# A change to a kernel

A Trainium2 kernel in Tile. Each change is traced through the code before it is run; then its result is given, and at the end why.

## The inputs

From the reference program:

~~~python
kernel_name = 'mk_seq_preln_d1_jaxref_r8_923712'
_drawn_inputs = setup_inputs
def setup_inputs(seed: int=0):
    np.random.seed(seed)
    _w = jnp.asarray
    def _L0_attn_setup():
        import jax, jax.numpy as jnp
        import numpy as np
        D_MODEL = 128
        D_STATE = 16
        D_CONV = 4
        EXPAND = 2
        D_INNER = EXPAND * D_MODEL
        DT_RANK = (D_MODEL + 15) // 16
        BATCH = 2
        SEQLEN = 256
        key = jax.random.key(seed)
        ks = jax.random.split(key, 8)
        s = lambda k, shape, scale: jax.random.normal(k, shape, dtype=jnp.float32) * scale
        return {'x': s(ks[0], (BATCH, SEQLEN, D_MODEL), 1.0), 'W_in': s(ks[1], (D_MODEL, 2 * D_INNER), D_MODEL ** (-0.5)), 'conv_w': s(ks[2], (D_INNER, 1, D_CONV), 0.3), 'conv_b': jnp.zeros((D_INNER,), dtype=jnp.float32), 'W_x': s(ks[3], (D_INNER, DT_RANK + 2 * D_STATE), D_INNER ** (-0.5)), 'W_dt': s(ks[4], (DT_RANK, D_INNER), 2.0 * DT_RANK ** (-0.5)), 'b_dt': s(ks[5], (D_INNER,), 0.1), 'A_log': jnp.log(jnp.tile(jnp.arange(1, D_STATE + 1, dtype=jnp.float32), (D_INNER, 1))), 'D': jnp.ones((D_INNER,), dtype=jnp.float32), 'W_out': s(ks[6], (D_INNER, D_MODEL), D_INNER ** (-0.5))}
    _L0_attn_in = _L0_attn_setup()
    def _L0_ffn_setup():
        import jax, jax.numpy as jnp
        import numpy as np
        B, T, C = (4, 256, 128)
        E, FF, TOPK = (8, 256, 2)
        key = jax.random.key(seed)
        k1, k2, k3, k4 = jax.random.split(key, 4)
        s_in = 1.0 / np.sqrt(C)
        s_ff = 1.0 / np.sqrt(FF)
        return {'x': jax.random.normal(k1, (B, T, C), dtype=jnp.float32), 'gate_w': jax.random.normal(k2, (E, C), dtype=jnp.float32) * s_in, 'w1': jax.random.normal(k3, (E, FF, C), dtype=jnp.float32) * s_in, 'w2': jax.random.normal(k4, (E, C, FF), dtype=jnp.float32) * s_ff}
    _L0_ffn_in = _L0_ffn_setup()
    _d = {'L0_attn_x': _L0_attn_in['x'], 'L0_attn_W_in': _L0_attn_in['W_in'], 'L0_attn_conv_w': _L0_attn_in['conv_w'], 'L0_attn_conv_b': _L0_attn_in['conv_b'], 'L0_attn_W_x': _L0_attn_in['W_x'], 'L0_attn_W_dt': _L0_attn_in['W_dt'], 'L0_attn_b_dt': _L0_attn_in['b_dt'], 'L0_attn_A_log': _L0_attn_in['A_log'], 'L0_attn_D': _L0_attn_in['D'], 'L0_attn_W_out': _L0_attn_in['W_out'], 'L0_ffn_gate_w': _L0_ffn_in['gate_w'], 'L0_ffn_w1': _L0_ffn_in['w1'], 'L0_ffn_w2': _L0_ffn_in['w2']}
    _x0 = _d['L0_attn_x']
    _d['L0_attn_x'] = jax.random.normal(jax.random.fold_in(jax.random.key(seed), 1), (32, 256, 128), dtype=_x0.dtype)
    del _x0
    return _d
def setup_inputs(seed=0):
    import zlib
    import numpy as np
    out = dict(_drawn_inputs(seed))
    spreads = {'L0_attn_conv_b': (0.0, 0.1), 'L0_attn_D': (1.0, 0.2)}
    factors = {'L0_attn_b_dt': 3.332}
    for name, (base, spread) in spreads.items():
        noise = np.random.default_rng([zlib.crc32(name.encode()), seed]).standard_normal(out[name].shape)
        drawn = base * np.exp(spread * noise) if base else spread * noise
        out[name] = jnp.asarray(drawn.astype(out[name].dtype))
    for name, factor in factors.items():
        out[name] = (out[name] * factor).astype(out[name].dtype)
    return out
~~~

## The kernel

This version passes the check below. Lines that stand in the diff are not repeated here, as marked.

~~~python
from contextlib import ExitStack
import concourse.bass as bass
import concourse.tile as tile
from concourse import mybir
# ... lines 5 to 10 stand in the diff
P = 128
BPT = 2
L = 256
TOK = BPT * L
Q = TOK // P
DI = 256
DC = DI // P
NS = 16
NP = NS // 2
RK = 8
KC = 4
PADL = 4
E = 8
FF = 256
# ... lines 25 to 38 stand in the diff
    tc: tile.TileContext,
    x: bass.AP,
    w_in: bass.AP,
    conv_w: bass.AP,
    conv_b: bass.AP,
    w_x: bass.AP,
    w_dt: bass.AP,
    b_dt: bass.AP,
    a_log: bass.AP,
    d_skip: bass.AP,
    w_out: bass.AP,
    gate_t: bass.AP,
    w1_t: bass.AP,
    w2_t: bass.AP,
    out: bass.AP,
):
    nc = tc.nc
    NT = x.shape[0] // TOK
    PSUM = bass.MemoryType.PSUM
    DRAM = bass.MemoryType.DRAM
    cp = ctx.enter_context(tc.tile_pool(name="const", bufs=1))
    pw = ctx.enter_context(tc.tile_pool(name="pw", bufs=2))
    ps_y = ctx.enter_context(tc.tile_pool(name="ps_y", bufs=1, space=PSUM))
    ps_u = ctx.enter_context(tc.tile_pool(name="ps_u", bufs=1, space=PSUM))
    ps_d = ctx.enter_context(tc.tile_pool(name="ps_d", bufs=1, space=PSUM))
    ps_w = ctx.enter_context(tc.tile_pool(name="ps_w", bufs=4, space=PSUM))
# ... lines 65 to 284 stand in the diff
            y = d["y"] = ps_y.tile([P, Q, P], F32, tag="y", name=f"y_{i}_{c}")
# ... lines 286 to 302 stand in the diff
                    start=False,
# ... lines 304 to 322 stand in the diff
                    po[:, q, :],
                    d["yt", c][:, q * P : (q + 1) * P],
                    wo_sb[:, c, :],
# ... lines 326 to 383 stand in the diff
                    pe[:, q, :],
                    hs[:, f, q * P : (q + 1) * P],
                    w2_sb[:, e, f, :],
# ... lines 387 to 394 stand in the diff
                )
            nc.gpsimd.tensor_tensor(x2, x2, sc, ALU.add)
        else:
            for q in range(Q):
# ... lines 399 to 479 stand in the diff
    L0_attn_conv_w,
    L0_attn_conv_b,
    L0_attn_W_x,
    L0_attn_W_dt,
    L0_attn_b_dt,
    L0_attn_A_log,
    L0_attn_D,
    L0_attn_W_out,
    L0_ffn_gate_w,
    L0_ffn_w1,
    L0_ffn_w2,
):
    import numpy as np
    import concourse.bacc as bacc
    from concourse.bass_utils import run_bass_kernel_spmd
    def per_channel(a):
        a = np.asarray(a)
        return np.moveaxis(a.reshape((DC, P) + a.shape[1:]), 0, 1)
    arrays = {
        "x": np.asarray(L0_attn_x).reshape(-1, P),
        "w_in": np.asarray(L0_attn_W_in),
        "conv_w": np.asarray(L0_attn_conv_w).reshape(DI, KC).T,
        "conv_b": per_channel(L0_attn_conv_b),
        "w_x": np.asarray(L0_attn_W_x),
        "w_dt": np.asarray(L0_attn_W_dt),
        "b_dt": np.asarray(L0_attn_b_dt).reshape(1, DI),
        "a_log": per_channel(L0_attn_A_log),
        "d_skip": per_channel(L0_attn_D),
        "w_out": np.asarray(L0_attn_W_out),
        "gate_t": np.asarray(L0_ffn_gate_w).T,
        "w1_t": np.transpose(np.asarray(L0_ffn_w1), (2, 0, 1)),
        "w2_t": np.transpose(np.asarray(L0_ffn_w2).reshape(E, P, FC, P), (3, 0, 2, 1)),
    }
    arrays = {f"in_{k}": np.ascontiguousarray(v) for k, v in arrays.items()}
    nc = bacc.Bacc("TRN2", target_bir_lowering=False, num_devices=1)
    args = [
        nc.dram_tensor(k, v.shape, mybir.dt.from_np(v.dtype), kind="ExternalInput").ap()
        for k, v in arrays.items()
    ]
    o = nc.dram_tensor("out", arrays["in_x"].shape, F32, kind="ExternalOutput").ap()
    with tile.TileContext(nc) as tc:
        mamba_moe_kernel(tc, *args, o)
    r = run_bass_kernel_spmd(nc, [arrays], core_ids=[0])
    return r.results[0]["out"].reshape(np.shape(L0_attn_x))
~~~

## The check

Each version is built for the chip and then run in the instruction-level simulator with its race detector on. The run must end, and the outputs must be finite and agree with the reference within bounds. A version can fail by a data race, a semaphore race, a deadlock, NaN or inf, wrong values, a read of memory that it has not written, or a refusal by the build. The simulator fills memory that was never written with NaN and refuses most reads of bytes that still belong to an earlier tile. Tile gives a tile its slot at its first write; tiles of one tag take their slots in the order in which the code first writes them, while other ready work may be reordered; a deadlock over slots is found when the kernel is built.

## Change 1, to the kernel above

~~~diff
--- before.py
+++ after.py
@@ -5,6 +5,7 @@
 from concourse.masks import make_identity
 from concourse._compat import with_exitstack
 F32 = mybir.dt.float32
+F32R = mybir.dt.float32r
 AF = mybir.ActivationFunctionType
 ALU = mybir.AluOpType
 AX = mybir.AxisListType
@@ -25,14 +26,23 @@
 FC = FF // P
 EPS = 1e-5
 STEPS = DC * NP
-BIG = 3.0e38
+DT0 = 2 * NS
+ONE = DT0 + RK
+HR = 64
+EXP_SET = "natural_log_exp_and_others"
 NDA = 9
 NB = 4
-NC_ = 5
-SILU_AT = 4
-EXP_AT = 10
-MOE_ACT = (1, 4, 6)
-NSMALL = 1.0e-38
+NC_ = 4
+NH = 3
+NHS = 8
+ON_ACT = (0, 1, 2, 7)
+T_YSUM, T_INPUT, T_SCAN = 0.0, 0.1, 0.55
+DECAYS_AT = {
+    0: -2.0, 1: -1.8, 2: -1.0, 3: -0.8, 4: 0.0, 5: 0.2, 6: 1.0, 7: 1.2, 8: 2.3,
+    9: 3.0, 10: 3.2, 11: 4.6, 12: 4.8, 13: 12.0, 14: 13.0, 15: 13.2,
+}
+IN_AT = (21.5, 22.5, 23.5, 24.3, 24.7, 25.3, 25.7, 26.5)
+OUT_AT = (26.7, 27.6, 28.6, 29.6, 30.6, 31.6, 32.6, 33.6)
 @with_exitstack
 def mamba_moe_kernel(
     ctx: ExitStack,
@@ -65,220 +75,266 @@
     dram = ctx.enter_context(tc.tile_pool(name="dram", bufs=2, space=DRAM))
     xq = x.rearrange("(n q p) d -> n p q d", q=Q, p=P)
     oq = out.rearrange("(n q p) d -> n p q d", q=Q, p=P)
-    def load_x(i, name):
-        t = pw.tile([P, Q, P], F32, tag="x", name=f"x_{name}{i}", bufs=3)
-        nc.sync.dma_start(out=t, in_=xq[i])
-        return t
-    x_first = load_x(0, "a")
-    w_in_sb = cp.tile([P, 2 * DI], F32, name="w_in_sb")
-    nc.sync.dma_start(out=w_in_sb, in_=w_in)
-    wc_sb = cp.tile([P, KC, DI], F32, name="wc_sb")
-    nc.sync.dma_start(out=wc_sb, in_=conv_w.unsqueeze(0).to_broadcast([P, KC, DI]))
-    DT0 = 2 * NS
-    NR = DT0 + RK + 1
-    wx_sb = cp.tile([P, DC, NR], F32, name="wx_sb")
-    nc.gpsimd.memset(wx_sb[:, :, NR - 1 :], 0.0)
-    wx_v = w_x.rearrange("(c p) n -> p c n", p=P)
-    nc.sync.dma_start(out=wx_sb[:, :, :DT0], in_=wx_v[:, :, RK:])
-    nc.sync.dma_start(out=wx_sb[:, :, DT0 : DT0 + RK], in_=wx_v[:, :, :RK])
+    ident = cp.tile([P, P], F32, name="ident")
+    cb_sb = cp.tile([P, DC], F32, name="cb_sb")
+    wx_sb = cp.tile([P, DC, HR], F32, name="wx_sb")
+    one_sb = cp.tile([P, 1], F32, name="one_sb")
     wdt_sb = cp.tile([P, DI], F32, name="wdt_sb")
-    nc.sync.dma_start(out=wdt_sb[DT0 : DT0 + RK, :], in_=w_dt)
-    nc.sync.dma_start(out=wdt_sb[DT0 + RK : NR, :], in_=b_dt)
-    cb_sb = cp.tile([P, DC], F32, name="cb_sb")
-    nc.scalar.dma_start(out=cb_sb, in_=conv_b)
-    dsk_sb = cp.tile([P, DC], F32, name="dsk_sb")
-    nc.scalar.dma_start(out=dsk_sb, in_=d_skip)
-    al_sb = cp.tile([P, DC, NS], F32, name="al_sb")
-    nc.scalar.dma_start(out=al_sb, in_=a_log)
+    a_sb = cp.tile([P, DC, NS], F32, name="a_sb")
+    dd_sb = cp.tile([P, DC, P], F32, name="dd_sb")
+    mhalf = cp.tile([P, Q], F32, name="mhalf")
+    before = cp.tile([P, E, E], F32, name="before")
     wo_sb = cp.tile([P, DC, P], F32, name="wo_sb")
-    nc.sync.dma_start(out=wo_sb, in_=w_out.rearrange("(c p) m -> p c m", p=P))
-    gt_sb = cp.tile([P, E], F32, name="gt_sb")
-    nc.sync.dma_start(out=gt_sb, in_=gate_t)
-    w1_sb = cp.tile([P, E, FF], F32, name="w1_sb")
-    nc.sync.dma_start(out=w1_sb, in_=w1_t)
     w2_sb = cp.tile([P, E, FC, P], F32, name="w2_sb")
-    nc.sync.dma_start(out=w2_sb, in_=w2_t)
-    ident = cp.tile([P, P], F32, name="ident")
-    make_identity(nc, ident)
-    mhalf = cp.tile([P, Q], F32, name="mhalf")
-    nc.gpsimd.memset(mhalf, -0.5)
-    before = cp.tile([P, E, E], F32, name="before")
-    nc.gpsimd.memset(before, 1.0)
-    nc.gpsimd.affine_select(
-        out=before,
-        in_=before,
-        compare_op=ALU.is_gt,
-        fill=0.0,
-        base=0,
-        pattern=[[1, E], [-1, E]],
-        channel_multiplier=0,
-    )
-    a_sb = cp.tile([P, DC, NS], F32, name="a_sb")
-    nc.scalar.activation(a_sb, al_sb, AF.Exp)
-    nc.vector.tensor_scalar_mul(a_sb, a_sb, -1.0)
-    nc.vector.tensor_mul(
-        wc_sb, wc_sb, w_in_sb[:, :DI].unsqueeze(1).to_broadcast([P, KC, DI])
-    )
-    dd_sb = cp.tile([P, DC, P], F32, name="dd_sb")
-    for c in range(DC):
-        nc.vector.tensor_scalar_mul(dd_sb[:, c, :], ident, dsk_sb[:, c : c + 1])
-    da_bufs = []
-    for k in range(NDA):
-        t = cp.tile([P, 2, BPT, L], F32, name=f"da_{k}", tag=f"da_{k}")
-        nc.gpsimd.memset(t[:, :, :, 0:1], 0.0)
-        da_bufs.append(t)
-    xt_bufs = []
-    for k in range(2):
-        t = cp.tile([P, BPT, PADL + L], F32, name=f"xt_{k}", tag=f"xt_{k}")
-        nc.gpsimd.memset(t[:, :, :PADL], 0.0)
-        xt_bufs.append(t)
+    wc_r = [cp.tile([P, KC, DI], F32R, name=f"wc_r{k}") for k in range(2)]
+    wr_r = [cp.tile([P, DI], F32R, name=f"wr_r{k}") for k in range(2)]
+    w1_r = [cp.tile([P, E, FF], F32R, name=f"w1_r{k}") for k in range(2)]
+    gt_r = [cp.tile([P, E], F32R, name=f"gt_r{k}") for k in range(2)]
+    xt1_r = [cp.tile([P, BPT, PADL + L], F32R, name=f"xt1_r{k}") for k in range(2)]
+    da_bufs = [cp.tile([P, 2, BPT, L], F32, name=f"da_{k}") for k in range(NDA)]
+    PARTS = ((0, 1), (1, 0), (0, 0))
+    def split(parts, src, eng=None):
+        (eng or nc.vector).tensor_copy(parts[0], src)
+        nc.vector.tensor_tensor(parts[1], src, parts[0].bitcast(F32), ALU.subtract)
     def flat(t):
         return t.rearrange("p a b -> p (a b)")
     def psw(name):
         return ps_w.tile([P, TOK], F32, tag="w", name=name)
-    def layernorm(src, name, eng):
-        st = pw.tile([P, Q, 6], F32, tag="st", name=f"st_{name}")
-        mv = pw.tile([P, Q, 2], F32, tag="mv", name=f"mv_{name}")
-        for q in range(Q):
-            nc.vector.bn_stats(st[:, q, :], src[:, q, :])
-        for q in range(Q):
-            nc.vector.bn_aggr(mv[:, q, :], st[:, q, :])
-        rs = pw.tile([P, Q], F32, tag="rs", name=f"rs_{name}")
-        ve = pw.tile([P, Q], F32, tag="ve", name=f"ve_{name}")
+    def big(name):
+        return pw.tile([P, DC, TOK], F32, tag="hs", name=name, bufs=NHS)
+    st = {}
+    todo = []
+    def at(time, piece):
+        todo.append((time, len(todo), piece))
+    def load_x(i, what):
+        t = pw.tile([P, Q, P], F32, tag="x", name=f"x{what}_{i}", bufs=2)
+        nc.sync.dma_start(out=t, in_=xq[i])
+        return t
+    def setup_first():
+        st[0] = {"x": load_x(0, "a")}
+        w_in_sb = big("w_in")[:, 0, :]
+        nc.sync.dma_start(out=w_in_sb, in_=w_in)
+        cwb = big("cwb").rearrange("p c (k d) -> p (c k) d", d=DI)
+        nc.scalar.dma_start(out=cwb, in_=conv_w.unsqueeze(0).to_broadcast([P, KC, DI]))
+        nc.scalar.dma_start(out=cb_sb, in_=conv_b)
+        nc.gpsimd.memset(wx_sb, 0.0)
+        wx_v = w_x.rearrange("(c p) n -> p c n", p=P)
+        nc.sync.dma_start(out=wx_sb[:, :, :DT0], in_=wx_v[:, :, RK:])
+        nc.sync.dma_start(out=wx_sb[:, :, DT0 : DT0 + RK], in_=wx_v[:, :, :RK])
+        for r in (DT0, HR + DT0):
+            nc.sync.dma_start(out=wdt_sb[r : r + RK, :], in_=w_dt)
+            nc.sync.dma_start(out=wdt_sb[r + RK : r + RK + 1, :], in_=b_dt)
+        al = pw.tile([P, DC, NS], F32, tag="sm0", name="al", bufs=1)
+        nc.scalar.dma_start(out=al, in_=a_log)
+        dsk = pw.tile([P, DC], F32, tag="sm1", name="dsk", bufs=1)
+        nc.scalar.dma_start(out=dsk, in_=d_skip)
+        nc.gpsimd.memset(mhalf, -0.5)
+        make_identity(nc, ident)
+        for t in xt1_r:
+            nc.gpsimd.memset(t.bitcast(F32)[:, :, :PADL], 0.0)
+        for t in da_bufs:
+            nc.gpsimd.memset(t[:, :, :, 0:1], 0.0)
+        nc.vector.tensor_mul(
+            cwb, cwb, w_in_sb[:, :DI].unsqueeze(1).to_broadcast([P, KC, DI])
+        )
+        split(wc_r, cwb)
+        split(wr_r, w_in_sb[:, DI:])
+        nc.vector.tensor_add(one_sb, ident[:, ONE : ONE + 1], ident[:, HR + ONE : HR + ONE + 1])
+        nc.scalar.preload_act_table_set(EXP_SET)
+        nc.scalar.activation(a_sb, al, AF.Exp)
+        nc.vector.tensor_scalar_mul(a_sb, a_sb, -1.0)
+        for c in range(DC):
+            nc.vector.tensor_scalar_mul(dd_sb[:, c, :], ident, dsk[:, c : c + 1])
+    def setup_rest():
+        nc.sync.dma_start(out=wo_sb, in_=w_out.rearrange("(c p) m -> p c m", p=P))
+        gt = pw.tile([P, E], F32, tag="sm0", name="gt", bufs=1)
+        nc.sync.dma_start(out=gt, in_=gate_t)
+        split(gt_r, gt)
+        for hf in range(2):
+            w1h = big(f"w1h{hf}").rearrange("p c (e f) -> p (c e) f", f=FF)
+            es = slice(hf * E // 2, (hf + 1) * E // 2)
+            nc.sync.dma_start(out=w1h, in_=w1_t[:, es, :])
+            split([t[:, es, :] for t in w1_r], w1h)
+        nc.sync.dma_start(out=w2_sb, in_=w2_t)
+        nc.gpsimd.memset(before, 1.0)
+        nc.gpsimd.affine_select(
+            out=before,
+            in_=before,
+            compare_op=ALU.is_gt,
+            fill=0.0,
+            base=0,
+            pattern=[[1, E], [-1, E]],
+            channel_multiplier=0,
+        )
+    def ln_stats(i, src, what):
+        d = st[i]
+        sta = pw.tile([P, Q, 6], F32, tag="st", name=f"st_{what}{i}")
+        mv = d["mv"] = pw.tile([P, Q, 2], F32, tag="mv", name=f"mv_{what}{i}")
+        for q in range(Q):
+            nc.vector.bn_stats(sta[:, q, :], src[:, q, :])
+        for q in range(Q):
+            nc.vector.bn_aggr(mv[:, q, :], sta[:, q, :])
+        ve = pw.tile([P, Q], F32, tag="ve", name=f"ve_{what}{i}")
         nc.vector.tensor_scalar_add(ve, mv[:, :, 1], EPS)
+        rs = d["rs"] = pw.tile([P, Q], F32, tag="rs", name=f"rs_{what}{i}")
         nc.gpsimd.tensor_tensor(rs, ve, mhalf, ALU.pow)
-        xn = pw.tile([P, Q, P], F32, tag="xn", name=f"xn_{name}", bufs=1)
-        for q in range(Q):
-            eng.tensor_scalar(
-                xn[:, q, :], src[:, q, :], mv[:, q, 0:1], rs[:, q : q + 1], ALU.subtract, ALU.mult
+    def ln_apply(i, src, what):
+        d = st[i]
+        mr = pw.tile([P, Q], F32, tag="mr", name=f"mr_{what}{i}")
+        nc.vector.scalar_tensor_tensor(mr, d["mv"][:, :, 0], -1.0, d["rs"], ALU.mult, ALU.mult)
+        xn = d["xn"] = pw.tile([P, Q, P], F32, tag="xn", name=f"xn_{what}{i}", bufs=1)
+        for q in range(Q):
+            nc.scalar.activation(
+                xn[:, q, :],
+                src[:, q, :],
+                AF.Identity,
+                bias=mr[:, q : q + 1],
+                scale=d["rs"][:, q : q + 1],
             )
-        return xn
     def transposes(dst, src):
         for q in range(Q):
             nc.tensor.transpose(dst[:, q * P : (q + 1) * P], src[:, q, :], ident)
-    st = {}
-    def stage_a(i):
-        d = st[i] = {}
-        xin = x_first if i == 0 else load_x(i, "a")
-        xn = layernorm(xin, f"a{i}", nc.gpsimd)
-        yield
+    def load_in(i):
+        st[i] = {"x": load_x(i, "a")}
+    def norm1(i):
+        ln_stats(i, st[i]["x"], "a")
+    def norm1_apply(i):
+        ln_apply(i, st[i]["x"], "a")
+    def norm1_t(i):
         pt = psw(f"pt_a{i}")
-        transposes(pt, xn)
-        xt = xt_bufs[i % 2]
-        nc.scalar.copy(xt[:, :, PADL:], pt.rearrange("p (s t) -> p s t", s=BPT))
-        yield
-        d["pc"] = []
-        for c in range(DC):
-            pc = psw(f"pc_{i}_{c}")
-            pcv = pc.rearrange("p (s t) -> p s t", s=BPT)
-            o = PADL - KC + 1
-            for k in range(KC):
+        transposes(pt, st[i]["xn"])
+        v = pt.rearrange("p (s t) -> p s t", s=BPT)
+        nc.scalar.copy(xt1_r[0][:, :, PADL:], v)
+        nc.vector.tensor_tensor(
+            xt1_r[1][:, :, PADL:], v, xt1_r[0].bitcast(F32)[:, :, PADL:], ALU.subtract
+        )
+    def conv(i, c):
+        pc = st[i]["pc", c] = psw(f"pc_{i}_{c}")
+        pcv = pc.rearrange("p (s t) -> p s t", s=BPT)
+        o = PADL - KC + 1
+        k = 0
+        for a, b in PARTS:
+            for j in range(KC):
                 nc.tensor.matmul(
                     pcv,
-                    wc_sb[:, k, c * P : (c + 1) * P],
-                    xt[:, :, o + k : o + k + L],
+                    wc_r[a][:, j, c * P : (c + 1) * P],
+                    xt1_r[b][:, :, o + j : o + j + L],
                     start=(k == 0),
-                    stop=(k == KC - 1),
-                )
-            d["pc"].append(pc)
-            yield
-        d["xt1"] = xt
-    def stage_silu(i):
-        d = st[i]
-        u = d["u"] = pw.tile([P, DC, TOK], F32, tag="u", name=f"u_{i}")
-        for c in range(DC):
-            nc.scalar.activation(u[:, c, :], d["pc"][c], AF.Silu, bias=cb_sb[:, c : c + 1])
-        yield
+                    stop=(k == 3 * KC - 1),
+                )
+                k += 1
+    def silu_u(i, c):
+        u = st[i]["u", c] = pw.tile([P, TOK], F32, tag="u", name=f"u_{i}_{c}", bufs=3)
+        nc.scalar.activation(u, st[i].pop(("pc", c)), AF.Silu, bias=cb_sb[:, c : c + 1])
+    def project(i):
+        d = st[i]
         pd = psw(f"pd_{i}")
         for c in range(DC):
-            nc.tensor.matmul(
-                pd[:NR, :], wx_sb[:, c, :], u[:, c, :], start=(c == 0), stop=(c == DC - 1)
+            for s in range(BPT):
+                nc.tensor.matmul(
+                    pd[s * HR : (s + 1) * HR, :L],
+                    wx_sb[:, c, :],
+                    d["u", c][:, s * L : (s + 1) * L],
+                    start=(c == 0),
+                    stop=(c == DC - 1),
+                    skip_group_check=True,
+                )
+        s_sb = d["s"] = pw.tile([P, L], F32, tag="s", name=f"s_{i}", bufs=1)
+        nc.scalar.activation(s_sb, pd[:, :L], AF.Identity, bias=one_sb)
+        bc = d["bc"] = dram.tile([DT0, TOK], F32, tag="bc", name=f"bc_{i}")
+        for s in range(BPT):
+            nc.sync.dma_start(
+                out=bc[:, s * L : (s + 1) * L], in_=s_sb[s * HR : s * HR + DT0, :]
             )
-        s_sb = d["s"] = pw.tile([NR, TOK], F32, tag="s", name=f"s_{i}", bufs=1)
-        nc.scalar.activation(s_sb, pd[:NR, :], AF.Identity, bias=ident[:NR, NR - 1 : NR])
-        bc = d["bc"] = dram.tile([DT0, TOK], F32, tag="bc", name=f"bc_{i}")
-        nc.sync.dma_start(out=bc, in_=s_sb[:DT0, :])
-        yield
-        g = d["g"] = pw.tile([P, Q, DI], F32, tag="g", name=f"g_{i}")
-        for s in range(BPT):
-            pg = psw(f"pg_{i}_{s}").rearrange("p (h d) -> p h d", h=L // P)
-            for hf in range(L // P):
+    def gates(i, s):
+        d = st[i]
+        if s == 0:
+            d["g"] = pw.tile([P, Q, DI], F32, tag="g", name=f"g_{i}")
+        pg = psw(f"pg_{i}_{s}").rearrange("p (h d) -> p h d", h=L // P)
+        for hf in range(L // P):
+            for k, (a, b) in enumerate(PARTS):
                 nc.tensor.matmul(
                     pg[:, hf, :],
-                    d["xt1"][:, s, PADL + hf * P : PADL + (hf + 1) * P],
-                    w_in_sb[:, DI:],
-                    start=True,
-                    stop=True,
-                )
-            nc.scalar.activation(
-                g[:, s * (L // P) : (s + 1) * (L // P), :], pg, AF.Silu
-            )
-            yield
-    def stage_delta(i):
-        d = st[i]
-        z = []
-        t = pw.tile([P, DC, TOK], F32, tag="hs", name=f"t_{i}", bufs=5)
+                    xt1_r[a][:, s, PADL + hf * P : PADL + (hf + 1) * P],
+                    wr_r[b],
+                    start=(k == 0),
+                    stop=(k == 2),
+                )
+        nc.scalar.activation(d["g"][:, s * (L // P) : (s + 1) * (L // P), :], pg, AF.Silu)
+    def delta_z(i):
+        d = st[i]
+        z = d["z"] = [psw(f"pz_{i}_{k}").rearrange("p (c t) -> p c t", c=DC) for k in range(BPT)]
         for c in range(DC):
-            pz = psw(f"pz_{i}_{c}")
-            nc.tensor.matmul(
-                pz, wdt_sb[DT0:NR, c * P : (c + 1) * P], d["s"][DT0:NR, :], start=True, stop=True
-            )
-            nc.scalar.activation(t[:, c, :], pz, AF.Abs)
-            z.append(pz)
-        nc.scalar.activation(t, t, AF.Exp, scale=-1.0)
-        w = pw.tile([P, DC, TOK], F32, tag="hs", name=f"w_{i}", bufs=5)
-        nc.scalar.activation(w, t, AF.Identity, bias=1.0)
-        lw = pw.tile([P, DC, TOK], F32, tag="hs", name=f"lw_{i}", bufs=5)
-        nc.scalar.activation(lw, w, AF.Ln)
-        nc.vector.scalar_tensor_tensor(t, w, 1.0, t, ALU.subtract, ALU.subtract)
-        nc.vector.tensor_tensor(lw, lw, t, ALU.subtract)
+            for k in range(BPT):
+                r = slice(k * HR + DT0, k * HR + ONE + 1)
+                nc.tensor.matmul(
+                    z[k][:, c, :], wdt_sb[r, c * P : (c + 1) * P], d["s"][r, :], start=True, stop=True
+                )
+        t = d["t"] = pw.tile([P, DC, TOK], F32, tag="t", name=f"t_{i}", bufs=1)
+        for k in range(BPT):
+            nc.scalar.activation(t[:, :, k * L : (k + 1) * L], z[k], AF.Abs)
+    def delta_exp(i):
+        d = st[i]
+        nc.scalar.preload_act_table_set(EXP_SET)
+        nc.scalar.activation(d["t"], d["t"], AF.Exp, scale=-1.0)
         de = d["de"] = pw.tile([P, DC, TOK], F32, tag="de", name=f"de_{i}")
-        for c in range(DC):
-            nc.vector.scalar_tensor_tensor(
-                de[:, c, :], z[c], 0.0, lw[:, c, :], ALU.max, ALU.add
-            )
+        nc.scalar.activation(de, d["t"], AF.Identity, bias=1.0)
+        nc.vector.scalar_tensor_tensor(d["t"], de, 1.0, d["t"], ALU.subtract, ALU.subtract)
+    def delta_ln(i):
+        de = st[i]["de"]
+        nc.scalar.activation(de, de, AF.Ln)
+        nc.vector.tensor_tensor(de, de, st[i]["t"], ALU.subtract)
+    def delta(i, k):
+        de = st[i]["de"][:, :, k * L : (k + 1) * L]
+        nc.vector.scalar_tensor_tensor(de, st[i]["z"][k], 0.0, de, ALU.max, ALU.add)
     def pair(k):
         return k // NP, (k % NP if k < NP else STEPS - 1 - k)
+    def da_of(i, k):
+        return da_bufs[(i * STEPS + k) % NDA]
     def decays(i, k):
         c, p = pair(k)
-        da = da_bufs[(i * STEPS + k) % NDA]
         de = st[i]["de"][:, c, :].rearrange("p (s t) -> p s t", s=BPT)
         for m in range(2):
             n = 2 * p + m
             nc.scalar.activation(
-                da[:, m, :, 1:], de[:, :, 1:], AF.Exp, scale=a_sb[:, c, n : n + 1]
+                da_of(i, k)[:, m, :, 1:], de[:, :, 1:], AF.Exp, scale=a_sb[:, c, n : n + 1]
             )
     rows = {}
-    def load_rows(i, k):
+    def load_rows(i, k, what):
         _, p = pair(k)
-        for what, nb, back in (("b", NB, NB), ("c", NC_, NC_ - 1)):
-            if k >= NP and k < NP + back:
-                rows[what, i, k] = rows[what, i, STEPS - 1 - k]
-                continue
-            r = pw.tile([P, 2, TOK], F32, tag=f"r{what}", name=f"r{what}_{i}_{k}", bufs=nb)
-            o = (0 if what == "b" else NS) + 2 * p
-            nc.sync.dma_start(
-                out=r, in_=st[i]["bc"][o : o + 2, :].unsqueeze(0).to_broadcast([P, 2, TOK])
-            )
-            rows[what, i, k] = r
+        nb, o = (NB, 0) if what == "b" else (NC_, NS)
+        back = nb if what == "b" else nb - 1
+        if NP <= k < NP + back:
+            rows[what, i, k] = rows[what, i, STEPS - 1 - k]
+            return
+        r = pw.tile([P, 2, TOK], F32, tag=f"r{what}", name=f"r{what}_{i}_{k}", bufs=nb)
+        o += 2 * p
+        nc.sync.dma_start(
+            out=r, in_=st[i]["bc"][o : o + 2, :].unsqueeze(0).to_broadcast([P, 2, TOK])
+        )
+        rows[what, i, k] = r
+    def drive(i, c):
+        du = st[i]["du"] = ps_u.tile([P, TOK], F32, tag="du", name=f"du_{i}_{c}")
+        nc.vector.tensor_mul(du, st[i]["de"][:, c, :], st[i]["u", c])
+    def inputs(i, k):
+        d = st[i]
+        db = d["db"] = ps_d.tile([P, 2, TOK], F32, tag="db", name=f"db_{i}_{k}")
+        nc.vector.tensor_mul(
+            db, d["du"].unsqueeze(1).to_broadcast([P, 2, TOK]), rows["b", i, k]
+        )
     def scan(i, k):
         d = st[i]
-        c, p = pair(k)
-        if k % NP == 0:
-            du = d["du"] = ps_u.tile([P, TOK], F32, tag="du", name=f"du_{i}_{c}")
-            nc.vector.tensor_mul(du, d["de"][:, c, :], d["u"][:, c, :])
-        rb = rows[("b", i, k)]
-        rc = rows[("c", i, k)]
-        db = ps_d.tile([P, 2, TOK], F32, tag="db", name=f"db_{i}_{k}")
-        nc.vector.tensor_mul(db, d["du"].unsqueeze(1).to_broadcast([P, 2, TOK]), rb)
-        h = pw.tile([P, 2, TOK], F32, tag="h", name=f"h_{i}_{k}", bufs=4)
-        da = da_bufs[(i * STEPS + k) % NDA]
+        h = d["h", k] = pw.tile([P, 2, TOK], F32, tag="h", name=f"h_{i}_{k}", bufs=NH)
         nc.vector.tensor_tensor_scan(
-            flat(h), da.rearrange("p a b c -> p (a b c)"), flat(db), 0.0, ALU.mult, ALU.add
+            flat(h),
+            da_of(i, k).rearrange("p a b c -> p (a b c)"),
+            flat(d["db"]),
+            0.0,
+            ALU.mult,
+            ALU.add,
         )
-        nc.gpsimd.tensor_tensor(h, h, rc, ALU.mult)
-        return h
-    def ysum(i, k, h):
+        nc.gpsimd.tensor_tensor(h, h, rows["c", i, k], ALU.mult)
+    def ysum(i, k):
         d = st[i]
         c, p = pair(k)
         if k % NP == 0:
@@ -286,17 +342,17 @@
             for q in range(Q):
                 nc.tensor.matmul(
                     y[:, q, :],
-                    d["u"][:, c, q * P : (q + 1) * P],
+                    d["u", c][:, q * P : (q + 1) * P],
                     dd_sb[:, c, :],
                     start=(q == 0),
                     stop=False,
                     skip_group_check=True,
                 )
-        y = d["y"]
+        h = d.pop(("h", k))
         for m in range(2):
             for q in range(Q):
                 nc.tensor.matmul(
-                    y[:, q, :],
+                    d["y"][:, q, :],
                     h[:, m, q * P : (q + 1) * P],
                     ident,
                     is_transpose=True,
@@ -304,19 +360,20 @@
                     stop=(k % NP == NP - 1 and m == 1),
                     skip_group_check=True,
                 )
-    def gated(i, c):
-        d = st[i]
-        yz = pw.tile([P, Q, P], F32, tag="yz", name=f"yz_{i}_{c}", bufs=1)
+    def gate(i, c):
+        d = st[i]
+        yz = d["yz"] = pw.tile([P, Q, P], F32, tag="yz", name=f"yz_{i}_{c}", bufs=1)
         nc.vector.tensor_mul(yz, d["y"], d["g"][:, :, c * P : (c + 1) * P])
+    def gate_t_(i, c):
         pt = psw(f"pyt_{i}_{c}")
-        transposes(pt, yz)
-        yt = pw.tile([P, TOK], F32, tag=f"yt{c}", name=f"yt_{i}_{c}", bufs=1)
+        transposes(pt, st[i]["yz"])
+        yt = st[i]["yt", c] = pw.tile([P, TOK], F32, tag=f"yt{c}", name=f"yt_{i}_{c}", bufs=1)
         nc.scalar.copy(yt, pt)
-        d["yt", c] = yt
-    def stage_c(i):
-        d = st[i]
-        xin = load_x(i, "c")
-        po = psw(f"po_{i}").rearrange("p (q d) -> p q d", q=Q)
+    def load_res(i):
+        st[i]["x"] = load_x(i, "c")
+    def out_proj(i):
+        d = st[i]
+        po = d["po"] = psw(f"po_{i}").rearrange("p (q d) -> p q d", q=Q)
         for q in range(Q):
             for c in range(DC):
                 nc.tensor.matmul(
@@ -326,58 +383,88 @@
                     start=(c == 0),
                     stop=(c == DC - 1),
                 )
+    def norm2(i):
+        d = st[i]
         x2 = d["x2"] = pw.tile([P, Q, P], F32, tag="x2", name=f"x2_{i}", bufs=2)
-        nc.vector.tensor_add(x2, xin, po)
-        xn = layernorm(x2, f"c{i}", nc.gpsimd)
-        yield
+        nc.vector.tensor_add(x2, d["x"], d["po"])
+        ln_stats(i, x2, "c")
+    def norm2_apply(i):
+        ln_apply(i, st[i]["x2"], "c")
+    def norm2_t(i):
+        d = st[i]
         pt = psw(f"pt_c{i}")
-        transposes(pt, xn)
-        xt = d["xt"] = pw.tile([P, TOK], F32, tag="xt", name=f"xt_c{i}", bufs=1)
-        nc.scalar.copy(xt, pt)
-        yield
+        transposes(pt, d["xn"])
+        xt = d["xt"] = [
+            pw.tile([P, TOK], F32R, tag=f"xt{k}", name=f"xt{k}_{i}", bufs=1) for k in range(2)
+        ]
+        nc.scalar.copy(xt[0], pt)
+        nc.vector.tensor_tensor(xt[1], pt, xt[0].bitcast(F32), ALU.subtract)
+    def router_scores(i):
+        d = st[i]
         psc = psw(f"psc_{i}")[:, : Q * E].rearrange("p (q e) -> p q e", q=Q)
         for q in range(Q):
-            nc.tensor.matmul(
-                psc[:, q, :], xt[:, q * P : (q + 1) * P], gt_sb, start=True, stop=True
-            )
-        s = pw.tile([P, Q, E], F32, tag="sc", name=f"sc_{i}")
+            for k, (a, b) in enumerate(PARTS):
+                nc.tensor.matmul(
+                    psc[:, q, :],
+                    d["xt"][a][:, q * P : (q + 1) * P],
+                    gt_r[b],
+                    start=(k == 0),
+                    stop=(k == 2),
+                )
+        s = d["sc"] = pw.tile([P, Q, E], F32, tag="sc", name=f"sc_{i}")
         nc.vector.tensor_copy(s, psc)
+    def router_rank(i, part):
+        d = st[i]
+        s = d["sc"]
         s_j = s.unsqueeze(2).to_broadcast([P, Q, E, E])
         s_e = s.unsqueeze(3).to_broadcast([P, Q, E, E])
-        gtr = pw.tile([P, Q, E, E], F32, tag="gtr", name=f"gtr_{i}", bufs=1)
-        nc.vector.tensor_tensor(gtr, s_j, s_e, ALU.is_gt)
-        eq = pw.tile([P, Q, E, E], F32, tag="eq", name=f"eq_{i}", bufs=1)
-        nc.vector.tensor_tensor(eq, s_j, s_e, ALU.is_equal)
-        nc.vector.tensor_mul(eq, eq, before.unsqueeze(1).to_broadcast([P, Q, E, E]))
-        nc.vector.tensor_add(gtr, gtr, eq)
-        rank = pw.tile([P, Q, E], F32, tag="rank", name=f"rank_{i}")
-        nc.vector.tensor_reduce(rank, gtr, AX.X, ALU.add)
-        mx = pw.tile([P, Q], F32, tag="mx", name=f"mx_{i}")
-        nc.vector.tensor_reduce(mx, s, AX.X, ALU.max)
-        ex = pw.tile([P, Q, E], F32, tag="ex", name=f"ex_{i}")
-        nc.vector.tensor_sub(ex, s, mx.unsqueeze(2).to_broadcast([P, Q, E]))
-        nc.scalar.activation(ex, ex, AF.Exp)
+        if part == 0:
+            eq = d["eq"] = pw.tile([P, Q, E, E], F32, tag="eq", name=f"eq_{i}", bufs=1)
+            nc.vector.tensor_tensor(eq, s_j, s_e, ALU.is_equal)
+        elif part == 1:
+            eq = d["eq"]
+            nc.vector.tensor_mul(eq, eq, before.unsqueeze(1).to_broadcast([P, Q, E, E]))
+        elif part == 2:
+            gtr = d["gtr"] = pw.tile([P, Q, E, E], F32, tag="gtr", name=f"gtr_{i}", bufs=1)
+            nc.vector.tensor_tensor(gtr, s_j, s_e, ALU.is_gt)
+        elif part == 3:
+            nc.vector.tensor_add(d["gtr"], d["gtr"], d["eq"])
+        elif part == 4:
+            rank = d["rank"] = pw.tile([P, Q, E], F32, tag="rank", name=f"rank_{i}")
+            nc.vector.tensor_reduce(rank, d["gtr"], AX.X, ALU.add)
+        else:
+            mx = pw.tile([P, Q], F32, tag="mx", name=f"mx_{i}")
+            nc.vector.tensor_reduce(mx, s, AX.X, ALU.max)
+            ex = d["ex"] = pw.tile([P, Q, E], F32, tag="ex", name=f"ex_{i}")
+            nc.vector.tensor_sub(ex, s, mx.unsqueeze(2).to_broadcast([P, Q, E]))
+    def router_exp(i):
+        nc.scalar.activation(st[i]["ex"], st[i]["ex"], AF.Exp)
+    def router_weights(i):
+        d = st[i]
         cw = d["cw"] = pw.tile([P, Q, E], F32, tag="cw", name=f"cw_{i}")
-        nc.vector.scalar_tensor_tensor(cw, rank, 2.0, ex, ALU.is_lt, ALU.mult)
+        nc.vector.scalar_tensor_tensor(cw, d["rank"], 2.0, d["ex"], ALU.is_lt, ALU.mult)
         sm = pw.tile([P, Q], F32, tag="sm", name=f"sm_{i}")
         nc.vector.tensor_reduce(sm, cw, AX.X, ALU.add)
         nc.vector.reciprocal(sm, sm)
         nc.vector.tensor_mul(cw, cw, sm.unsqueeze(2).to_broadcast([P, Q, E]))
-        yield
     def moe_in(i, e):
         d = st[i]
-        hs = d["hs", e] = pw.tile([P, FC, TOK], F32, tag="hs", name=f"hs_{i}_{e}", bufs=5)
+        hs = d["hs", e] = big(f"hs_{i}_{e}")
         for f in range(FC):
             pf = psw(f"pf_{i}_{e}_{f}")
-            nc.tensor.matmul(
-                pf, w1_sb[:, e, f * P : (f + 1) * P], d["xt"], start=True, stop=True
-            )
+            for k, (a, b) in enumerate(PARTS):
+                nc.tensor.matmul(
+                    pf,
+                    w1_r[a][:, e, f * P : (f + 1) * P],
+                    d["xt"][b],
+                    start=(k == 0),
+                    stop=(k == 2),
+                )
             nc.scalar.activation(hs[:, f, :], pf, AF.Silu)
     def moe_out(i, e):
         d = st[i]
-        hs = d["hs", e]
-        x2, cw = d["x2"], d["cw"]
-        pe = psw(f"pe_{i}_{e}").rearrange("p (q d) -> p q d", q=Q)
+        hs = d.pop(("hs", e))
+        pe = d["pe", e] = psw(f"pe_{i}_{e}").rearrange("p (q d) -> p q d", q=Q)
         for q in range(Q):
             for f in range(FC):
                 nc.tensor.matmul(
@@ -387,8 +474,12 @@
                     start=(f == 0),
                     stop=(f == FC - 1),
                 )
-        if e in MOE_ACT:
-            sc = pw.tile([P, Q, P], F32, tag="sc_o", name=f"sco_{i}_{e}", bufs=1)
+    def moe_add(i, e):
+        d = st[i]
+        x2, cw = d["x2"], d["cw"]
+        pe = d.pop(("pe", e))
+        if e in ON_ACT:
+            sc = pw.tile([P, Q, P], F32, tag="sco", name=f"sco_{i}_{e}", bufs=1)
             for q in range(Q):
                 nc.scalar.activation(
                     sc[:, q, :], pe[:, q, :], AF.Copy, scale=cw[:, q, e : e + 1]
@@ -399,81 +490,63 @@
                 nc.vector.scalar_tensor_tensor(
                     x2[:, q, :], pe[:, q, :], cw[:, q, e : e + 1], x2[:, q, :], ALU.mult, ALU.add
                 )
-    def stage_moe(i):
-        for e in range(E):
-            moe_in(i, e)
-            if e >= 2:
-                moe_out(i, e - 2)
-            yield
-        for e in (E - 2, E - 1):
-            moe_out(i, e)
-            yield
+    def store(i):
         nc.sync.dma_start(out=oq[i], in_=st[i]["x2"])
         del st[i]
-    def run(g):
-        for _ in g:
-            pass
-    total = NT * STEPS
-    made = [0]
-    def make_decays(upto):
-        while made[0] < min(upto, total):
-            decays(made[0] // STEPS, made[0] % STEPS)
-            made[0] += 1
-    loaded = [0]
-    def make_rows(upto):
-        while loaded[0] < min(upto, total) and "bc" in st.get(loaded[0] // STEPS, {}):
-            load_rows(loaded[0] // STEPS, loaded[0] % STEPS)
-            loaded[0] += 1
-    with tc.manual_schedule(engines={mybir.EngineType.Activation}):
-        run(stage_a(0))
-        run(stage_silu(0))
-        make_rows(NB)
-        stage_delta(0)
-        pend = []
-        for i in range(NT):
-            c_gen = stage_c(i - 1) if i > 0 else iter(())
-            a_gen = stage_a(i + 1) if i + 1 < NT else iter(())
-            silu = None
-            for k in range(STEPS):
-                gk = i * STEPS + k
-                if k < SILU_AT:
-                    make_decays(i * STEPS + SILU_AT - 1 + 2 + 2 * k)
-                elif k >= EXP_AT:
-                    if k == EXP_AT and i + 1 < NT:
-                        stage_delta(i + 1)
-                    make_decays(gk + 3 + (k - EXP_AT) // 2)
-                make_rows(gk + NB)
-                h = scan(i, k)
-                pend.append((i, k, h))
-                if len(pend) > 1:
-                    ysum(*pend.pop(0))
-                    pi, pk, _ = (i, k - 1, None) if k > 0 else (i - 1, STEPS - 1, None)
-                    if pk % NP == NP - 1:
-                        gated(pi, pk // NP)
-                        if pk == STEPS - 1:
-                            next(c_gen, None)
-                if 0 < k < SILU_AT:
-                    next(c_gen, None)
-                    next(a_gen, None)
-                    if k >= 2:
-                        next(a_gen, None)
-                if k == SILU_AT:
-                    run(c_gen)
-                    run(a_gen)
-                    sg = stage_silu(i + 1) if i + 1 < NT else iter(())
-                    mg = stage_moe(i - 1) if i > 0 else iter(())
-                    next(sg, None)
-                if SILU_AT <= k < EXP_AT:
-                    next(mg, None)
-                    next(sg, None)
-                    next(mg, None)
-                elif k >= EXP_AT:
-                    next(mg, None)
-        while pend:
-            ysum(*pend.pop(0))
-        gated(NT - 1, DC - 1)
-        run(stage_c(NT - 1))
-        run(stage_moe(NT - 1))
+    at(-100, setup_first)
+    at(-9.0, setup_rest)
+    for i in range(NT):
+        o = i * STEPS
+        def on(time, fn, *args, o=o, i=i):
+            at(o + time, lambda: fn(i, *args))
+        if i > 0:
+            on(-26.0, load_in)
+        on(-23.3, norm1)
+        on(-21.6, norm1_apply)
+        on(-15.4, norm1_t)
+        on(-12.9, conv, 0)
+        on(-11.9, conv, 1)
+        on(-11.0, silu_u, 0)
+        on(-10.9, silu_u, 1)
+        on(-10.6, project)
+        on(-8.6, gates, 0)
+        on(-8.4, gates, 1)
+        on(-5.9, delta_z)
+        on(-5.0, delta_exp)
+        on(-4.2, delta_ln)
+        on(-3.6, delta, 0)
+        on(-3.3, delta, 1)
+        for k in range(STEPS):
+            on(DECAYS_AT[k], decays, k)
+            on(max(k - NB, -4) + 0.6 if k < NP else k - NB + 0.6, load_rows, k, "b")
+            on(max(k - NC_, -4) + 1.6 if k < NP else k - NC_ + 1.6, load_rows, k, "c")
+            if k % NP == 0:
+                on(k + T_INPUT - 0.05, drive, k // NP)
+            on(k + T_INPUT, inputs, k)
+            on(k + T_SCAN, scan, k)
+            on(k + 2 + T_YSUM, ysum, k)
+        for c in range(DC):
+            e = (c + 1) * NP
+            on(e + 1.2, gate, c)
+            on(e + 1.8, gate_t_, c)
+        on(14.0, load_res)
+        on(18.4, out_proj)
+        on(19.2, norm2)
+        on(20.3, norm2_apply)
+        on(21.0, norm2_t)
+        on(21.6, router_scores)
+        for k in range(6):
+            on(22.2 + 0.4 * k, router_rank, k)
+        on(27.9, router_exp)
+        on(27.95, router_weights)
+        for e in range(E):
+            on(IN_AT[e], moe_in, e)
+            on(OUT_AT[e], moe_out, e)
+            on(max(OUT_AT[e] + 0.7, 28.0), moe_add, e)
+        on(35.0, store)
+    with tc.manual_schedule():
+        for _, _, piece in sorted(todo, key=lambda v: v[:2]):
+            piece()
 def kernel(
     L0_attn_x,
     L0_attn_W_in,
~~~

### Trace

1. Hunks in order.
- Imports: adds `F32R`.
- Constants: `DT0`=32, `ONE`=40, `HR`=64, `NC_` 5→4, `NH`=3, `NHS`=8, timing tables.
- Setup: float32r pairs `wc_r`, `wr_r`, `w1_r`, `gt_r`, `xt1_r` filled by `split`; staging in tags "hs", "sm0", "sm1"; tag "x" bufs 3→2.
- Layernorm: the apply moves to ScalarE; new tag "mr".
- `conv`, `gates`, `router_scores`, `moe_in`: three float32r matmuls per product.
- `project`, `delta_z`: sequence s sits at partition s·64; tags "u" (bufs 3), "s", "t".
- Scan: split into `drive`, `inputs`, `scan`; `back` for "c" becomes 3.
- `ysum`, `gate`, `out_proj`, `moe_out`, `moe_add`: split into pieces; the tag "w" PSUM tiles now live across pieces.
- Tail: a time-sorted list under `tc.manual_schedule()` with no engine set.

2. SBUF per partition, in KiB, with `TOK`=512. Const: `ident` 0.5, `wx_sb` 0.5, `wdt_sb` 1, `dd_sb` 1, `wo_sb` 1, `w2_sb` 8, `wc_r` 8, `wr_r` 2, `w1_r` 16, `xt1_r` 2×2080 B = 4.06, `da_bufs` 36, small tiles 0.6; total 78.7.
`pw`: "hs" 32, "x" 4, "xn" 2, "u" 6, "s" 1, "g" 8, "t" 4, "de" 8, "rb" 16, "rc" 16, "h" 12, "yz" 2, "yt" 4, "x2" 4, "xt" 4, "eq" and "gtr" 2, "sco" 2, small tiles about 1.8; total 128.8.
In bytes, with 32 B padding: the const small tiles are 32+32+128+32+256+64 = 544, so const is 512+512+1024+1024+1024+8192+8192+2048+16384+4160+36864+544 = 80480. The large `pw` tags are 127×1024 = 130048. The small ones are sm0 128, sm1 32, st 192, mv/ve/rs/mr/mx/sm 6×64 = 384, sc/rank/ex/cw 4×256 = 1024, which makes 1760. The sum is 212288 against about 208 KiB. The Trainium skill, "SBUF — State Buffer", gives about 208 KiB usable, so about 500 bytes remain. It fits narrowly, provided the unprinted `dram` line and `make_identity` take no SBUF. PSUM is unchanged at 1+1+2+4 = 8 banks.

3. Do the four "w" slots suffice? Put tile j's events on one period of 16 steps (time mod 16).
- pt_a −15.4→0.6, freed at once. pyt(c1) 17.8→1.8, at once. po 18.4→2.4, held to 3.2.
- pc0 3.1–5.0, pc1 4.1–5.1, pt_c 5.0, pd 5.4, pf 5.5, psc 5.6, pf 6.5, pg 7.4 and 7.6, pf 7.5 to 10.5, pyt(c0) 9.8.
- z0 and z1 are written at 10.1 and held to 12.4 and 12.7.
- pe0 is 10.7–12.0 and pe1 11.6–12.3. At 11.6 the live tiles are z0, z1, pe0, pe1, which is exactly four.
- pe2 at 12.6 follows the release of pe0, pe1 and z0. The pf7 tiles at 10.5 find two free slots.
If slots were handed out strictly in rotation, pe1 would be five allocations after z1 and pe0 would be four after z0 (order z0, z1, pf7a, pf7b, pe0). pe0 would then wait on `delta` at 12.4, which VectorE issues after `moe_add` 0's dependents. Allocation takes from a free pool, so pe0 takes the slot pf7a left and the count closes at four.

4. Other rotating tags.
- "u", bufs 3: u(i,0) lives −11 to ysum k=0 at 2.0, and u(i,1) lives −10.9 to 10.0. u(i+1,·) are written at 5.0 and 5.1, so three are live.
- "hs", 8: hs0..7 are written 21.5–26.5 and the first release is at 26.7, so eight are live, with "t" now in its own tag. `w1h0` and `w1h1` at −9 are freed at once.
- "x", 2: xa(i+2) lives 6.0–10.4 and xc(i) lives 14–19.2. For tile 0, xa(1) is loaded at −10, after xa(0) is freed at −21.6.
- "x2": 19.2–35.0, with two slots.
- "h", 3: h_k lives k+0.55 to k+2, so two are live.
- `da_bufs`, mod 9: decays 13 at 12.0 reuses step 4's buffer. Decays (i+1, 7) at 17.2 reuses step 14's buffer, scanned at 14.55. Decays (i+1, 0) at 14.0 needs de(i+1), finished at 12.7.
- "xt1_r", single: written at −15.4, last read at −8.4, next write at 0.6.
None of these exceeds its slots.

5. Row tiles. For "c", step k loads at k−2.4 and is read at k+0.55. Steps 8, 9, 10 reuse the tiles of steps 7, 6, 5, so c5 lives to 10.55, c6 to 9.55, c7 to 8.55. c11 loads at 8.6 into c4's slot and c12 at 9.6 follows the release of c7 and c6. At 4.6 the live tiles are c5, c6, c7, with c4 just read at 4.55.
For "b", steps 8–11 reuse 7, 6, 5, 4. b7 loads at 3.6, after b3's read at 3.1. b12 loads at 8.6, after b7's last read at 8.1. Pair check: `pair(8)` gives p = 15−8 = 7, matching step 7. The first load at −3.4 follows `project` at −10.6. The assignments to `rows` precede their reads.

6. `project` has two groups in one bank. The order is (c0,s0,start), (c0,s1,start), (c1,s0), (c1,s1). s0 writes partitions 0–63 and s1 writes 64–127. The Trainium skill, "PSUM — Partial Sum Buffer", says a first matmul clears the bits only in the quadrants it writes, so s1's start leaves s0's bits set. `nc.gpsimd.memset(wx_sb, 0.0)` makes columns 40–63 zero, so all of `pd[:, :L]` is written. `one_sb` is 1 at partitions 40 and 104, which gives the bias rows.

7. `delta_z` row tiles. r is 32:41 for k=0 and 96:105 for k=1. `wdt_sb` is loaded at rows 32–40 and 96–104, which are exactly those ranges. The two row tiles write `z[0]` and `z[1]`, separate tiles and so separate banks, which satisfies the same PSUM page's ban on two row tiles in one bank. `de[:, :, k*L:(k+1)*L]` is [P,2,256] and matches `z[k]`.

8. Softplus arithmetic. t = e^{−|z|}, de = 1+t, t ← (de−1)−t, de ← ln(de) − t + max(z,0). This is the old sequence, done in place. In the layernorm, mr = −mean·rs and xn = x·rs + mr, which is correct. `d["mv"]` and `d["rs"]` belong to each tile's own dict.

9. Split products. `PARTS` gives hi·lo + lo·hi + hi·hi, and only lo·lo is dropped, which is small when hi is a rounding of the source. In `gates` the second half's `start` clears the bank's bits after the first half's group has finished, so the data stays. The float32r tiles are written by engines and not by DMA, so no cast DMA occurs on SP. The subtractions take one PSUM input each. The pad memset goes through `bitcast(F32)` and is later read as float32r. The Trainium skill does not say whether the builder accepts that. It does note that float32r matmuls force the full column group, and all of them here have 128 output partitions.

10. Cross-engine order under manual scheduling. `router_exp` at 27.9 and `router_weights` at 27.95 precede the first `moe_add` at 28.0. `gate` c0 at 9.2 follows ysum 7 at 9.0 and precedes the new `y` at 10.0. `gate` c1 at 17.2 precedes the next tile's ysum 0 at 18.0. `drive` at 8.05 follows inputs 7 at 7.1. `gt` takes "sm0" after `al` is read in `setup_first`. The last tile's `store` is at 35.0, after the add at 34.3.

11. Weighing. No certain fault appears. The possible ones are builder refusals: the SBUF margin of about 500 bytes, the float32r pad, and the four-slot peak of tag "w". The riskiest new access is the interleaved accumulation into `pd`, closed by `pd[s * HR : (s + 1) * HR, :L]`, which puts the two groups in separate quadrants. The forecast is a pass.

Verdict before the run: it passes the check (chance of passing: 66 in 100).

### Result

The version passed the check.

## Why change 1 passed

A near version failed with a data race:

~~~text
PsumBankConflict: PSUM bank conflict (core 0): PE WRITE(pz_0_1_270) and the earlier PE WRITE(pz_0_1_270) both use PSUM bank 6, partitions 0-31, and nothing orders them: the earlier instruction is PE instruction #46 and engine PE is only synchronized with PE instructions through #32. PSUM collision: two Tensor Engine matmuls from different row tiles (stationary operands at SBUF partitions 96 and 32, tiling mode 32x128) write the same PSUM bank quadrant (partitions 0-127 and 0-127) without ordering. The PE array runs different row tiles of one tiling mode concurrently; on trn2 this is NRT error 1004 (PSUM_COLLISION) at 4 or more fp32 columns per matmul and silently wrong sums at 1-2 columns.
[cut]
~~~

From that version to this one:

~~~diff
--- before.py
+++ after.py
@@ -264,19 +264,14 @@
     def delta_z(i):
         d = st[i]
-        z = d["z"] = [psw(f"pz_{i}_{c}") for c in range(DC)]
-        for k in range(DC):
-            for s in range(BPT):
-                c = (k + s) % DC
-                r = slice(s * HR + DT0, s * HR + ONE + 1)
-                nc.tensor.matmul(
-                    z[c][:, s * L : (s + 1) * L],
-                    wdt_sb[r, c * P : (c + 1) * P],
-                    d["s"][r, :],
-                    start=True,
-                    stop=True,
+        z = d["z"] = [psw(f"pz_{i}_{k}").rearrange("p (c t) -> p c t", c=DC) for k in range(BPT)]
+        for c in range(DC):
+            for k in range(BPT):
+                r = slice(k * HR + DT0, k * HR + ONE + 1)
+                nc.tensor.matmul(
+                    z[k][:, c, :], wdt_sb[r, c * P : (c + 1) * P], d["s"][r, :], start=True, stop=True
                 )
         t = d["t"] = pw.tile([P, DC, TOK], F32, tag="t", name=f"t_{i}", bufs=1)
-        for c in range(DC):
-            nc.scalar.activation(t[:, c, :], z[c], AF.Abs)
+        for k in range(BPT):
+            nc.scalar.activation(t[:, :, k * L : (k + 1) * L], z[k], AF.Abs)
     def delta_exp(i):
         d = st[i]
@@ -290,9 +285,7 @@
         nc.scalar.activation(de, de, AF.Ln)
         nc.vector.tensor_tensor(de, de, st[i]["t"], ALU.subtract)
-    def delta(i, c):
-        de = st[i]["de"]
-        nc.vector.scalar_tensor_tensor(
-            de[:, c, :], st[i]["z"][c], 0.0, de[:, c, :], ALU.max, ALU.add
-        )
+    def delta(i, k):
+        de = st[i]["de"][:, :, k * L : (k + 1) * L]
+        nc.vector.scalar_tensor_tensor(de, st[i]["z"][k], 0.0, de, ALU.max, ALU.add)
     def pair(k):
         return k // NP, (k % NP if k < NP else STEPS - 1 - k)
~~~

The most fragile place is `delta_z`. `project` puts sequence k at partition `k * HR`, so the stationary operands `wdt_sb[r, ...]` start at partition 32 (k=0) and 96 (k=1), which are two row tiles. The rule comes from the Trainium skill, "PSUM — Partial Sum Buffer", and the message states the same: two TensorE writes from different row tiles of one tiling mode must not reach one bank and quadrant unordered, and queue order does not order them.

The passing line allocates by sequence: `z = d["z"] = [psw(f"pz_{i}_{k}")... for k in range(BPT)]`, written as `z[k][:, c, :]`. `z[0]` receives only the row tile at 32 and `z[1]` only the one at 96, each tile filling one 2 KiB bank.

The near version allocated by channel, `z[c][:, s * L : (s + 1) * L]` with `c = (k + s) % DC`. Its order is z[0] from 32, z[1] from 96, z[1] from 32, z[0] from 96. The second and third matmuls write `pz_0_1` back to back from partitions 96 and 32, which matches the message. Disjoint columns did not help, since the bank is the same. At 256 columns per matmul, both sources put that case at error 1004 on trn2; a chip run of either version is not run.

The trace in hindsight. The forecast was right. Step 7 decided it by placing the two row tiles in `z[0]` and `z[1]`, though step 11 named `pd` as the riskiest access instead.

Step 3 has two false statements, neither affecting its count of four live tiles. "pe1 would be five allocations after z1": it is four (pf7a, pf7b, pe0, pe1). "VectorE issues after `moe_add` 0's dependents": experts 0 to 2 are in `ON_ACT`, so VectorE's first add is expert 3 at 30.3 (14.3), after `delta` at 12.4.

Three smaller slips change no conclusion. Step 1 has `xt1_r` filled by `split`, but `norm1_t` writes it. Step 2 calls the `dram` line unprinted, but the diff prints it with `space=DRAM`. Step 9 gives each subtraction one PSUM input, but the one in `split` reads only SBUF.

Step 2's sum of 212288 recounts correctly with padding to 32 B; step 3 relied on free-pool allocation. The pass settles SBUF space, the "w" slots and the float32r pad for the build and simulator only.

To carry over. When a change moves matmul operands to different start partitions with a short contraction, list which row tile writes each PSUM tile, and check that no bank and quadrant receives unordered writes from two row tiles of one tiling mode, even at disjoint columns.
